# A change to a kernel

A Trainium2 kernel in Tile for eight cores. Each change is traced through the code before it is run; then its result is given, and at the end why.

## The inputs

From the reference program:

~~~python
kernel_name = 'mk_cond_resid_d2_seqx_r2_7f5997'
_drawn_inputs = setup_float32
def setup_float32(seed: int=0):
    np.random.seed(seed)
    _w = jnp.asarray
    def _rec_inputs():
        import jax
        import jax.numpy as jnp
        _rk = jax.random.key(0)
        x = -0.000125 + 0.9999 * jax.random.normal(jax.random.fold_in(_rk, 1), (8, 512, 512), jnp.float32)
        _lenS = 512 - jax.random.randint(jax.random.fold_in(_rk, 7), (8,), 0, max(1, 512 // 4) + 1, jnp.int32)
        _lenS2 = 512 - jax.random.randint(jax.random.fold_in(_rk, 8), (8,), 0, max(1, 512 // 4) + 1, jnp.int32)
        cond_1024 = 0.00513981 + 1.0024 * jax.random.normal(jax.random.fold_in(_rk, 11), (8, 512), jnp.float32)
        return (x, cond_1024)
    x, cond_1024 = _rec_inputs()
    def _L0_cond_setup():
        import jax, jax.numpy as jnp
        import numpy as np
        IN_FEATURES = 512
        OUT_FEATURES = 512
        BATCH = 32
        SEQ = 512
        EPS = 1e-08
        key = jax.random.key(0)
        k1, k2, k3 = jax.random.split(key, 3)
        Efou = jax.random.normal(k1, (BATCH, SEQ, IN_FEATURES), dtype=jnp.float32)
        y = jax.random.normal(k2, (BATCH, IN_FEATURES), dtype=jnp.float32)
        weight = jax.random.normal(k3, (IN_FEATURES, OUT_FEATURES), dtype=jnp.float32)
        return {'Efou': Efou, 'y': y, 'weight': weight}
    _L0_cond_all = _L0_cond_setup()
    _L0_cond_in = {k: v for k, v in _L0_cond_all.items() if k in ('weight',)}
    del _L0_cond_all
    def _L1_cond_setup():
        import jax, jax.numpy as jnp
        import numpy as np
        EPS = 1e-08
        key = jax.random.key(0)
        ks = jax.random.split(key, 8)
        B, S, D, H = (8, 1024, 512, 512)
        scale = 1.0 / np.sqrt(D)
        return {'input_seq': jax.random.normal(ks[0], (B, S, D), dtype=jnp.float32), 'initial_hidden': jax.random.normal(ks[1], (B, H), dtype=jnp.float32), 'W_f': jax.random.normal(ks[2], (H, D), dtype=jnp.float32) * scale, 'b_f': jnp.zeros((H,), dtype=jnp.float32), 'W_i': jax.random.normal(ks[3], (H, D), dtype=jnp.float32) * scale, 'b_i': jnp.zeros((H,), dtype=jnp.float32), 'W_h': jax.random.normal(ks[4], (H, D), dtype=jnp.float32) * scale, 'b_h': jnp.zeros((H,), dtype=jnp.float32)}
    _L1_cond_all = _L1_cond_setup()
    _L1_cond_in = {k: v for k, v in _L1_cond_all.items() if k in ('W_f', 'b_f', 'W_i', 'b_i', 'W_h', 'b_h')}
    del _L1_cond_all
    return {'x': x, 'cond_1024': cond_1024, 'L0_cond_weight': _L0_cond_in['weight'], 'L1_cond_W_f': _L1_cond_in['W_f'], 'L1_cond_b_f': _L1_cond_in['b_f'], 'L1_cond_W_i': _L1_cond_in['W_i'], 'L1_cond_b_i': _L1_cond_in['b_i'], 'L1_cond_W_h': _L1_cond_in['W_h'], 'L1_cond_b_h': _L1_cond_in['b_h']}
def setup_float32(seed=0):
    import zlib
    import numpy as np
    out = dict(_drawn_inputs(seed))
    spreads = {'L1_cond_b_f': (0.0, 0.8), 'L1_cond_b_i': (0.0, 0.8), 'L1_cond_b_h': (0.0, 0.8)}
    factors = {'L1_cond_W_f': 6.228, 'L1_cond_W_i': 7.557, 'L1_cond_W_h': 4.47}
    for name, (base, spread) in spreads.items():
        noise = np.random.default_rng([zlib.crc32(name.encode()), seed]).standard_normal(out[name].shape)
        drawn = base * np.exp(spread * noise) if base else spread * noise
        out[name] = jnp.asarray(drawn.astype(out[name].dtype))
    for name, factor in factors.items():
        out[name] = (out[name] * factor).astype(out[name].dtype)
    return out
def setup_inputs():
    return {k: jnp.asarray(v).astype(jnp.bfloat16) for k, v in setup_float32(0).items()}
~~~

## The kernel

This version passes the check below.

~~~python
import math
from concourse import mybir
import concourse.bass as bass
from concourse.libnrt import (
    PhysicalAddress,
    get_dma_mask_from_physical,
    logical_to_physical_core_id,
)
ACT = mybir.ActivationFunctionType
OP = mybir.AluOpType
ET = mybir.EngineType
BF = mybir.dt.bfloat16
F32 = mybir.dt.float32
F16 = mybir.dt.float16
EPS = 1e-8
P = 128
S = 512
D = 512
HC = 256
NH = D // HC
CORES = 8
NT = D // P
WARM = 5
def input_shard_spec():
    b = ("core_a", "core_b", "hbm")
    gate = (None, ("core_b", "hbm"))
    return {
        "x": (b, None, None),
        "cond_1024": (b, None),
        "L1_cond_W_f": gate,
        "L1_cond_W_i": gate,
        "L1_cond_W_h": gate,
    }
def _target(arm):
    base = arm.logical - arm.logical % CORES
    return [
        logical_to_physical_core_id(base + r, arm.node_id_4, trn_type="TRN2")
        for r in range(CORES)
    ]
def kernel(tc, ins, outs):
    nc = tc.nc
    out = outs[0]
    x, cond, W = ins["x"], ins["cond_1024"], ins["L0_cond_weight"]
    gate_w = [ins["L1_cond_W_f"], ins["L1_cond_W_i"], ins["L1_cond_W_h"]]
    gate_b = [ins["L1_cond_b_f"], ins["L1_cond_b_i"], ins["L1_cond_b_h"]]
    V, A, G, T = nc.vector, nc.scalar, nc.gpsimd, nc.tensor
    with (
        tc.sbuf_pool(name="sb", bufs=1) as sb,
        tc.tile_pool(name="ps", bufs=1, space=bass.MemoryType.PSUM) as ps,
    ):
        def t(name, shape, dt=BF):
            return sb.tile(shape, dt, name=name)
        def bank(tag, bufs):
            def make(name, shape=(P, 512), dt=F32):
                return ps.tile(list(shape), dt, name=name, tag=tag, bufs=bufs)
            return make
        atile, gtile = bank("a", 4), bank("g", 4)
        small = t("small", [4 * NT, P])
        gn = t("gn", [P, 3, NH, P])
        xn = t("xn", [P, 4, D])
        wn = t("wn", [P, 4, D])
        xv = x[0].rearrange("(c p) i -> p c i", p=P)
        wv = W.rearrange("(k p) o -> p k o", p=P)
        pid = nc.sync.partition_id()
        row = pid // 4
        for g in range(3):
            gv = gate_w[g].rearrange("(a t p) q -> p t a q", a=NH, p=P)
            nc.sync.dma_start(out=gn[:, g], in_=gv[:, bass.ds(row, 1)].rearrange("p t a q -> p (t a) q"))
        for c in range(2):
            nc.sync.dma_start(out=xn[:, 2 * c : 2 * c + 2], in_=xv[:, 2 * c : 2 * c + 2])
        nc.scalar.dma_start(out=small[0:NT], in_=cond.rearrange("u (k q) -> (u k) q", q=P))
        for g in range(3):
            nc.scalar.dma_start(out=small[(g + 1) * NT : (g + 2) * NT], in_=gate_b[g].rearrange("(k q) -> k q", q=P))
        for k in range(4):
            nc.sync.dma_start(out=wn[:, k], in_=wv[:, k])
        ident = t("ident", [P, P])
        ones = t("ones", [P, 512])
        epsc = t("epsc", [P, 1], F32)
        epsq = t("epsq", [P, 1], F32)
        cb = t("cb", [P, 4 * NT], F32)
        ys = t("ys", [P, NT], F32)
        mine = [t(f"mine{hh}", [P, 3 * P]) for hh in range(NH)]
        every = [t(f"every{hh}", [P, CORES, 3 * P]) for hh in range(NH)]
        xT = t("xT", [P, 4, S])
        ws = t("ws", [P, 4, D])
        wsq = t("wsq", [P, 4, D])
        dl = t("dl", [P, NT], F32)
        dd = t("dd", [P, NT], F32)
        x1T = t("x1T", [P, 4, S])
        x1m = t("x1m", [P, 2, S])
        dh0 = t("dh0", [P, NT, P])
        big = [[t(f"big{hh}{pr}", [P, CORES, 2, HC]) for pr in range(2)] for hh in range(NH)]
        res = [[t(f"res{hh}{pr}", [P, 2, HC]) for pr in range(2)] for hh in range(NH)]
        H = [
            dict(
                f=t(f"f{n}", [P, S], F32),
                i=t(f"i{n}", [P, S], F32),
                s=t(f"s{n}", [P, S], F32),
                F=t(f"F{n}", [P, S], F32),
                lg=t(f"lg{n}", [P, S], F32),
                lF=t(f"lF{n}", [P, S], F32),
                pre=t(f"pre{n}", [P, S + 1], F32),
                gi=t(f"gi{n}", [P, S]),
                ic=t(f"ic{n}", [P, S]),
                icg=t(f"icg{n}", [P, S]),
                er=t(f"er{n}", [P, S]),
                ep=t(f"ep{n}", [P, S]),
                rn=t(f"rn{n}", [P, S]),
                hid=t(f"hid{n}", [P, S]),
            )
            for n in range(NT)
        ]
        pieces = [(hh, pr) for hh in range(NH) for pr in range(2)]
        with (
            tc.collective(
                replica_groups=[list(range(CORES))],
                shared_outs=[e[:] for e in every] + [big[hh][pr][:] for hh, pr in pieces],
                sems=NH + len(pieces),
            ) as cc,
            tc.manual_schedule(engines={ET.PE, ET.Activation, ET.DVE, ET.Pool}),
        ):
            A.preload_act_table_set("natural_log_exp_and_others")
            G.memset(ident[:], 0.0)
            G.affine_select(out=ident[:], in_=ident[:], compare_op=OP.not_equal, fill=1.0, base=0, pattern=[[-1, P]], channel_multiplier=1)
            V.memset(ones[:], 1.0)
            V.memset(epsc[:], EPS)
            V.memset(epsq[:], EPS * EPS)
            for n in range(NT):
                V.memset(H[n]["pre"][:, 0:1], 0.0)
            warm = gtile("warm")
            def warmup(n):
                for _ in range(n):
                    T.matmul(warm[:], ones[:, 0:P], ones[:], start=True, stop=True)
            warmup(WARM)
            cbp = gtile("cbp", (P, 4 * NT), BF)
            T.transpose(cbp[:], small[:], ident[0 : 4 * NT, 0 : 4 * NT])
            V.tensor_copy(cb[:], cbp[:])
            V.tensor_scalar(ys[:], cbp[:, 0:NT], 1.0 / math.sqrt(D), None, OP.mult)
            for hh in range(NH):
                mp = gtile(f"mp{hh}", (P, 3 * P), BF)
                for g in range(3):
                    T.transpose(mp[:, g * P : (g + 1) * P], gn[:, g, hh], ident[:])
                V.tensor_copy(mine[hh][:], mp[:])
                cc.remote_dma_broadcast_einops(every[hh][:], mine[hh][:], remote_sem=cc.sems[hh], repeat="R p f -> S p R f")
            for hh in range(NH):
                cc.wait_inc(cc.sems[hh], 16, acquire=[every[hh][:]])
            for k in range(4):
                xp = gtile(f"xp{k}", (P, 512), BF)
                for c in range(4):
                    T.transpose(xp[:, c * P : (c + 1) * P], xn[:, c, k * P : (k + 1) * P], ident[:])
                (V.tensor_copy if k % 2 == 0 else A.copy)(xT[:, k, :], xp[:])
            for n in range(NT):
                V.tensor_scalar(dh0[:, n], ident[:], cb[:, n : n + 1], None, OP.mult)
            x1p = [atile(f"x1p{o}") for o in range(4)]
            vps = gtile("vps")
            for k in range(4):
                V.tensor_scalar(ws[:, k], wn[:, k], ys[:, k : k + 1], None, OP.mult)
                if k % 2 == 0:
                    A.activation(wsq[:, k], wn[:, k], ACT.Square, scale=ys[:, k : k + 1])
                else:
                    V.tensor_tensor(wsq[:, k], ws[:, k], ws[:, k], OP.mult)
                for o in range(4):
                    if k == 3 and o == 2:
                        for v in range(4):
                            for q in range(4):
                                T.matmul(vps[:, v : v + 1], wsq[:, q, v * P : (v + 1) * P], ones[:, 0:1], start=(q == 0), stop=(q == 3))
                    T.matmul(x1p[o][:], ws[:, k, o * P : (o + 1) * P], xT[:, k, :], start=(k == 0), stop=(k == 3))
            A.activation(dl[:], vps[:, 0:NT], ACT.Ln, bias=epsc[:])
            A.activation(dd[:], dl[:], ACT.Exp, scale=-0.5)
            for o in (1, 3):
                A.activation(x1m[:, o // 2], x1p[o][:], ACT.Identity, scale=dd[:, o : o + 1])
            for o in range(4):
                if o % 2 == 0:
                    V.scalar_tensor_tensor(x1T[:, o], x1p[o][:], dd[:, o : o + 1], xT[:, o], OP.mult, OP.add)
                else:
                    V.tensor_tensor(x1T[:, o], x1m[:, o // 2], xT[:, o], OP.add)
            def gate(p, g, n, ks):
                hh, ht = divmod(n, 2)
                for k in ks:
                    T.matmul(p[:], every[hh][:, ht * 4 + k, g * P : (g + 1) * P], x1T[:, k], start=(k == 0), stop=(k == 3))
            def bias(g, n):
                return cb[:, (g + 1) * NT + n : (g + 1) * NT + n + 1]
            def sigmoid(p, g, n):
                A.activation(H[n]["fi"[g]][:], p[:], ACT.Sigmoid, bias=bias(g, n))
            def sums(n, eng):
                h = H[n]
                eng.tensor_tensor(h["s"][:], h["f"][:], h["i"][:], OP.add)
                V.scalar_tensor_tensor(h["F"][:], h["i"][:], EPS, h["f"][:], OP.mult, OP.add)
            def logs(n):
                h = H[n]
                A.activation(h["lg"][:], h["s"][:], ACT.Ln, bias=epsc[:])
                A.activation(h["lF"][:], h["F"][:], ACT.Ln, bias=epsq[:])
                V.tensor_tensor_scan(h["pre"][:, 1:], h["lF"][:], h["lg"][:], 0.0, OP.add, OP.subtract)
            def cand(n):
                h = H[n]
                cp = atile(f"cp{n}")
                gate(cp, 2, n, range(4))
                return cp
            def cand_dve(n, cp):
                h = H[n]
                V.scalar_tensor_tensor(h["ic"][:], cp[:], bias(2, n), h["i"][:], OP.add, OP.mult)
            def inv(n):
                h = H[n]
                A.activation(h["gi"][:], h["lg"][:], ACT.Exp, scale=-1.0)
                V.tensor_tensor(h["icg"][:], h["ic"][:], h["gi"][:], OP.mult)
            def decay(n):
                h = H[n]
                A.activation(h["er"][:], h["pre"][:, 0:S], ACT.Exp, scale=-1.0, bias=h["pre"][:, S : S + 1])
                V.tensor_tensor(h["rn"][:], h["icg"][:], h["er"][:], OP.mult)
            def carry(n):
                h = H[n]
                A.activation(h["ep"][:], h["pre"][:, 1:], ACT.Exp)
            def hidden(n, pr):
                h = H[n]
                lo, hi = pr * 2 * P, (pr + 1) * 2 * P
                start = h["hid"][:, lo - 1 : lo] if pr else 0.0
                V.tensor_tensor_scan(h["hid"][:, lo:hi], h["rn"][:, lo:hi], ones[:, lo:hi], start, OP.add, OP.mult)
            def out_piece(hh, pr, eng):
                op = atile(f"op{hh}{pr}", (P, 2, HC))
                for j in range(2):
                    sl = slice((2 * pr + j) * P, (2 * pr + j + 1) * P)
                    for ht in range(2):
                        n = 2 * hh + ht
                        oc = op[:, j, ht * P : (ht + 1) * P]
                        T.matmul(oc, x1T[:, n, sl], ident[:], start=(ht == 0), stop=False)
                        T.matmul(oc, H[n]["ep"][:, sl], dh0[:, n], start=False, stop=False)
                        T.matmul(oc, H[n]["hid"][:, sl], ident[:], start=False, stop=(ht == 1))
                eng(res[hh][pr][:], op[:])
                n = 2 * hh + pr
                for arm in tc.SwitchCoreId([ET.Pool], n=512):
                    if arm.logical % CORES == 0:
                        continue
                    phys = _target(arm)
                    to = PhysicalAddress.from_phys(phys[0], node_id=arm.node_id_4)
                    cc.remote_dma(
                        big[hh][pr][:, arm.logical % CORES],
                        res[hh][pr][:],
                        remote_sem=cc.sems[NH + n],
                        pid=to.pnc,
                        routing_id=to.rid,
                        dma_engine_mask=get_dma_mask_from_physical(int(arm) % 128, phys[0]),
                    )
            A.preload_act_table_set("sigmoid_and_others")
            gp = [gtile(f"gp{n}{g}") for n in range(2) for g in range(2)]
            for k in range(2):
                for m in range(4):
                    gate(gp[m], m % 2, m // 2, [k])
            for n in range(2):
                for g in range(2):
                    gate(gp[2 * n + g], g, n, (2, 3))
            for m in range(4):
                sigmoid(gp[m], m % 2, m // 2)
            sums(0, V)
            sums(1, V)
            cps = [cand(0), cand(1)]
            A.preload_act_table_set("natural_log_exp_and_others")
            cand_dve(0, cps[0])
            logs(0)
            cand_dve(1, cps[1])
            logs(1)
            inv(0)
            decay(0)
            inv(1)
            decay(1)
            carry(0)
            carry(1)
            gq = [gtile(f"gp{n}{g}") for n in (2, 3) for g in range(2)]
            for m in range(4):
                gate(gq[m], m % 2, 2 + m // 2, range(4))
            cps = [cand(2)]
            hidden(0, 0)
            hidden(1, 0)
            out_piece(0, 0, V.tensor_copy)
            cps.append(cand(3))
            hidden(0, 1)
            hidden(1, 1)
            out_piece(0, 1, V.tensor_copy)
            A.preload_act_table_set("sigmoid_and_others")
            for m in range(4):
                sigmoid(gq[m], m % 2, 2 + m // 2)
            sums(2, G)
            sums(3, G)
            A.preload_act_table_set("natural_log_exp_and_others")
            cand_dve(2, cps[0])
            logs(2)
            cand_dve(3, cps[1])
            logs(3)
            inv(2)
            decay(2)
            inv(3)
            decay(3)
            carry(2)
            carry(3)
            hidden(2, 0)
            hidden(3, 0)
            out_piece(1, 0, A.copy)
            hidden(2, 1)
            hidden(3, 1)
            out_piece(1, 1, A.copy)
            for arm in tc.SwitchCoreId([ET.Pool, ET.SP], n=512):
                if arm.logical % CORES:
                    continue
                phys = _target(arm)
                inc = sum(bin(get_dma_mask_from_physical(q, phys[0])).count("1") for q in phys[1:])
                for n, (hh, pr) in enumerate(pieces):
                    view = out[:, pr * 2 * P : (pr + 1) * 2 * P, hh * HC : (hh + 1) * HC].rearrange("b (c p) o -> p b c o", p=P)
                    nc.sync.dma_start(out=view[:, 0], in_=res[hh][pr][:])
                    cc.wait_inc(cc.sems[NH + n], inc, acquire=[big[hh][pr][:]])
                    for c in range(2):
                        nc.sync.dma_start(out=view[:, 1:, c], in_=big[hh][pr][:, 1:, c])
~~~

## The check

Each version is built for the chip and then run in the instruction-level simulator with its race detector on. The run must end, and the outputs must be finite and agree with the reference within bounds. A version can fail by a data race, a semaphore race, a deadlock, NaN or inf, wrong values, a read of memory that it has not written, or a refusal by the build. The simulator fills memory that was never written with NaN and refuses most reads of bytes that still belong to an earlier tile. Tile gives a tile its slot at its first write; tiles of one tag take their slots in the order in which the code first writes them, while other ready work may be reordered; a deadlock over slots is found when the kernel is built.

## Change 1, to the kernel above

~~~diff
--- before.py
+++ after.py
@@ -12,6 +12,7 @@
 BF = mybir.dt.bfloat16
 F32 = mybir.dt.float32
 F16 = mybir.dt.float16
+GATES = ("L1_cond_W_f", "L1_cond_W_i", "L1_cond_W_h")
 EPS = 1e-8
 P = 128
 S = 512
@@ -20,17 +21,10 @@
 NH = D // HC
 CORES = 8
 NT = D // P
-WARM = 5
 def input_shard_spec():
     b = ("core_a", "core_b", "hbm")
-    gate = (None, ("core_b", "hbm"))
-    return {
-        "x": (b, None, None),
-        "cond_1024": (b, None),
-        "L1_cond_W_f": gate,
-        "L1_cond_W_i": gate,
-        "L1_cond_W_h": gate,
-    }
+    gate = (("core_a", "core_b"), "hbm")
+    return {"x": (b, None, None), "cond_1024": (b, None), **{w: gate for w in GATES}}
 def _target(arm):
     base = arm.logical - arm.logical % CORES
     return [
@@ -41,7 +35,7 @@
     nc = tc.nc
     out = outs[0]
     x, cond, W = ins["x"], ins["cond_1024"], ins["L0_cond_weight"]
-    gate_w = [ins["L1_cond_W_f"], ins["L1_cond_W_i"], ins["L1_cond_W_h"]]
+    gate_w = [ins[w] for w in GATES]
     gate_b = [ins["L1_cond_b_f"], ins["L1_cond_b_i"], ins["L1_cond_b_h"]]
     V, A, G, T = nc.vector, nc.scalar, nc.gpsimd, nc.tensor
     with (
@@ -55,32 +49,29 @@
                 return ps.tile(list(shape), dt, name=name, tag=tag, bufs=bufs)
             return make
         atile, gtile = bank("a", 4), bank("g", 4)
-        small = t("small", [4 * NT, P])
-        gn = t("gn", [P, 3, NH, P])
+        crow = t("crow", [NT, P])
+        brow = t("brow", [3 * NT, P])
+        gn = t("gn", [P, 3, 2 * P])
         xn = t("xn", [P, 4, D])
         wn = t("wn", [P, 4, D])
         xv = x[0].rearrange("(c p) i -> p c i", p=P)
         wv = W.rearrange("(k p) o -> p k o", p=P)
-        pid = nc.sync.partition_id()
-        row = pid // 4
+        nc.sync.dma_start(out=xn[:, 0:2], in_=xv[:, 0:2])
+        nc.sync.dma_start(out=crow[:], in_=cond.rearrange("u (k q) -> (u k) q", q=P))
+        nc.sync.dma_start(out=xn[:, 2:4], in_=xv[:, 2:4])
         for g in range(3):
-            gv = gate_w[g].rearrange("(a t p) q -> p t a q", a=NH, p=P)
-            nc.sync.dma_start(out=gn[:, g], in_=gv[:, bass.ds(row, 1)].rearrange("p t a q -> p (t a) q"))
-        for c in range(2):
-            nc.sync.dma_start(out=xn[:, 2 * c : 2 * c + 2], in_=xv[:, 2 * c : 2 * c + 2])
-        nc.scalar.dma_start(out=small[0:NT], in_=cond.rearrange("u (k q) -> (u k) q", q=P))
-        for g in range(3):
-            nc.scalar.dma_start(out=small[(g + 1) * NT : (g + 2) * NT], in_=gate_b[g].rearrange("(k q) -> k q", q=P))
-        for k in range(4):
-            nc.sync.dma_start(out=wn[:, k], in_=wv[:, k])
+            nc.sync.dma_start(out=gn[:, g], in_=gate_w[g][:, :])
+        for ks in (slice(0, 1), slice(1, 2), slice(2, 4)):
+            nc.sync.dma_start(out=wn[:, ks], in_=wv[:, ks])
         ident = t("ident", [P, P])
         ones = t("ones", [P, 512])
         epsc = t("epsc", [P, 1], F32)
         epsq = t("epsq", [P, 1], F32)
-        cb = t("cb", [P, 4 * NT], F32)
+        h0 = t("h0", [P, NT], F32)
+        cb = t("cb", [P, 3 * NT], F32)
         ys = t("ys", [P, NT], F32)
-        mine = [t(f"mine{hh}", [P, 3 * P]) for hh in range(NH)]
-        every = [t(f"every{hh}", [P, CORES, 3 * P]) for hh in range(NH)]
+        mine = [t(f"mine{g}", [P, 2 * P]) for g in range(3)]
+        every = [t(f"every{g}", [P, CORES, 2 * P]) for g in range(3)]
         xT = t("xT", [P, 4, S])
         ws = t("ws", [P, 4, D])
         wsq = t("wsq", [P, 4, D])
@@ -89,8 +80,11 @@
         x1T = t("x1T", [P, 4, S])
         x1m = t("x1m", [P, 2, S])
         dh0 = t("dh0", [P, NT, P])
-        big = [[t(f"big{hh}{pr}", [P, CORES, 2, HC]) for pr in range(2)] for hh in range(NH)]
-        res = [[t(f"res{hh}{pr}", [P, 2, HC]) for pr in range(2)] for hh in range(NH)]
+        pieces = [(hh, st) for hh in range(NH) for st in range(4)]
+        big = [t(f"big{n}", [P, CORES, HC]) for n in range(len(pieces))]
+        res = [t(f"res{n}", [P, HC]) for n in range(len(pieces))]
+        rT = [t(f"rT{hh}", [P, 4, HC]) for hh in range(NH)]
+        tri = t("tri", [P, P])
         H = [
             dict(
                 f=t(f"f{n}", [P, S], F32),
@@ -106,67 +100,78 @@
                 er=t(f"er{n}", [P, S]),
                 ep=t(f"ep{n}", [P, S]),
                 rn=t(f"rn{n}", [P, S]),
-                hid=t(f"hid{n}", [P, S]),
             )
             for n in range(NT)
         ]
-        pieces = [(hh, pr) for hh in range(NH) for pr in range(2)]
         with (
             tc.collective(
                 replica_groups=[list(range(CORES))],
-                shared_outs=[e[:] for e in every] + [big[hh][pr][:] for hh, pr in pieces],
-                sems=NH + len(pieces),
+                shared_outs=[b[:] for b in every + big],
+                sems=3 + len(pieces),
             ) as cc,
             tc.manual_schedule(engines={ET.PE, ET.Activation, ET.DVE, ET.Pool}),
         ):
             A.preload_act_table_set("natural_log_exp_and_others")
             G.memset(ident[:], 0.0)
             G.affine_select(out=ident[:], in_=ident[:], compare_op=OP.not_equal, fill=1.0, base=0, pattern=[[-1, P]], channel_multiplier=1)
+            for g in range(3):
+                G.dma_start(out=brow[g * NT : (g + 1) * NT], in_=gate_b[g].rearrange("(k q) -> k q", q=P))
             V.memset(ones[:], 1.0)
             V.memset(epsc[:], EPS)
             V.memset(epsq[:], EPS * EPS)
             for n in range(NT):
                 V.memset(H[n]["pre"][:, 0:1], 0.0)
+            G.affine_select(out=tri[:], in_=ones[:, 0:P], compare_op=OP.is_ge, fill=0.0, base=0, pattern=[[1, P]], channel_multiplier=-1)
             warm = gtile("warm")
             def warmup(n):
                 for _ in range(n):
                     T.matmul(warm[:], ones[:, 0:P], ones[:], start=True, stop=True)
-            warmup(WARM)
-            cbp = gtile("cbp", (P, 4 * NT), BF)
-            T.transpose(cbp[:], small[:], ident[0 : 4 * NT, 0 : 4 * NT])
-            V.tensor_copy(cb[:], cbp[:])
-            V.tensor_scalar(ys[:], cbp[:, 0:NT], 1.0 / math.sqrt(D), None, OP.mult)
-            for hh in range(NH):
-                mp = gtile(f"mp{hh}", (P, 3 * P), BF)
-                for g in range(3):
-                    T.transpose(mp[:, g * P : (g + 1) * P], gn[:, g, hh], ident[:])
-                V.tensor_copy(mine[hh][:], mp[:])
-                cc.remote_dma_broadcast_einops(every[hh][:], mine[hh][:], remote_sem=cc.sems[hh], repeat="R p f -> S p R f")
-            for hh in range(NH):
-                cc.wait_inc(cc.sems[hh], 16, acquire=[every[hh][:]])
-            for k in range(4):
+            def x_tile(k):
                 xp = gtile(f"xp{k}", (P, 512), BF)
                 for c in range(4):
                     T.transpose(xp[:, c * P : (c + 1) * P], xn[:, c, k * P : (k + 1) * P], ident[:])
                 (V.tensor_copy if k % 2 == 0 else A.copy)(xT[:, k, :], xp[:])
-            for n in range(NT):
-                V.tensor_scalar(dh0[:, n], ident[:], cb[:, n : n + 1], None, OP.mult)
+            def share(g, eng):
+                mp = atile(f"mp{g}", (P, 2 * P), BF)
+                for k in range(2):
+                    T.transpose(mp[:, k * P : (k + 1) * P], gn[:, g, k * P : (k + 1) * P], ident[:])
+                eng(mine[g][:], mp[:])
+                cc.remote_dma_broadcast_einops(every[g][:], mine[g][:], remote_sem=cc.sems[g], repeat="R p f -> S p R f")
+            warmup(7)
+            x_tile(0)
+            ccp = atile("ccp", (P, NT), BF)
+            T.transpose(ccp[:], crow[:], ident[0:NT, 0:NT])
+            V.tensor_scalar(ys[:], ccp[:], 1.0 / math.sqrt(D), None, OP.mult)
+            V.tensor_copy(h0[:], ccp[:])
+            share(0, A.copy)
+            x_tile(1)
+            share(1, A.copy)
+            share(2, A.copy)
+            for g in range(3):
+                cc.wait_inc(cc.sems[g], 16, acquire=[every[g][:]])
             x1p = [atile(f"x1p{o}") for o in range(4)]
             vps = gtile("vps")
             for k in range(4):
                 V.tensor_scalar(ws[:, k], wn[:, k], ys[:, k : k + 1], None, OP.mult)
-                if k % 2 == 0:
+                if k < 2:
                     A.activation(wsq[:, k], wn[:, k], ACT.Square, scale=ys[:, k : k + 1])
                 else:
                     V.tensor_tensor(wsq[:, k], ws[:, k], ws[:, k], OP.mult)
+                if k == 3:
+                    for v in range(4):
+                        for q in range(4):
+                            T.matmul(vps[:, v : v + 1], wsq[:, q, v * P : (v + 1) * P], ones[:, 0:1], start=(q == 0), stop=(q == 3))
                 for o in range(4):
-                    if k == 3 and o == 2:
-                        for v in range(4):
-                            for q in range(4):
-                                T.matmul(vps[:, v : v + 1], wsq[:, q, v * P : (v + 1) * P], ones[:, 0:1], start=(q == 0), stop=(q == 3))
                     T.matmul(x1p[o][:], ws[:, k, o * P : (o + 1) * P], xT[:, k, :], start=(k == 0), stop=(k == 3))
+                if k < 2:
+                    x_tile(k + 2)
+            cbp = gtile("cbp", (P, 3 * NT), BF)
+            T.transpose(cbp[:], brow[:], ident[0 : 3 * NT, 0 : 3 * NT])
+            for n in range(NT):
+                V.tensor_scalar(dh0[:, n], ident[:], h0[:, n : n + 1], None, OP.mult)
             A.activation(dl[:], vps[:, 0:NT], ACT.Ln, bias=epsc[:])
             A.activation(dd[:], dl[:], ACT.Exp, scale=-0.5)
+            V.tensor_copy(cb[:], cbp[:])
             for o in (1, 3):
                 A.activation(x1m[:, o // 2], x1p[o][:], ACT.Identity, scale=dd[:, o : o + 1])
             for o in range(4):
@@ -175,21 +180,27 @@
                 else:
                     V.tensor_tensor(x1T[:, o], x1m[:, o // 2], xT[:, o], OP.add)
             def gate(p, g, n, ks):
-                hh, ht = divmod(n, 2)
                 for k in ks:
-                    T.matmul(p[:], every[hh][:, ht * 4 + k, g * P : (g + 1) * P], x1T[:, k], start=(k == 0), stop=(k == 3))
+                    w = every[g][:, 2 * n + k // 2, (k % 2) * P : (k % 2 + 1) * P]
+                    T.matmul(p[:], w, x1T[:, k], start=(k == 0), stop=(k == 3))
             def bias(g, n):
-                return cb[:, (g + 1) * NT + n : (g + 1) * NT + n + 1]
+                return cb[:, g * NT + n : g * NT + n + 1]
             def sigmoid(p, g, n):
                 A.activation(H[n]["fi"[g]][:], p[:], ACT.Sigmoid, bias=bias(g, n))
-            def sums(n, eng):
-                h = H[n]
-                eng.tensor_tensor(h["s"][:], h["f"][:], h["i"][:], OP.add)
-                V.scalar_tensor_tensor(h["F"][:], h["i"][:], EPS, h["f"][:], OP.mult, OP.add)
-            def logs(n):
-                h = H[n]
-                A.activation(h["lg"][:], h["s"][:], ACT.Ln, bias=epsc[:])
-                A.activation(h["lF"][:], h["F"][:], ACT.Ln, bias=epsq[:])
+            def sums(n, pool=False):
+                h = H[n]
+                if pool:
+                    G.tensor_tensor(h["s"][:], h["f"][:], h["i"][:], OP.add)
+                    V.scalar_tensor_tensor(h["F"][:], h["i"][:], EPS, h["f"][:], OP.mult, OP.add)
+                else:
+                    V.scalar_tensor_tensor(h["s"][:], h["f"][:], EPS, h["i"][:], OP.add, OP.add)
+                    V.scalar_tensor_tensor(h["F"][:], h["s"][:], EPS, h["f"][:], OP.mult, OP.add)
+            def logs(n, pool=False):
+                h = H[n]
+                A.activation(h["lg"][:], h["s"][:], ACT.Ln, bias=epsc[:] if pool else 0.0)
+                A.activation(h["lF"][:], h["F"][:], ACT.Ln, bias=epsq[:] if pool else 0.0)
+            def prefix(n):
+                h = H[n]
                 V.tensor_tensor_scan(h["pre"][:, 1:], h["lF"][:], h["lg"][:], 0.0, OP.add, OP.subtract)
             def cand(n):
                 h = H[n]
@@ -202,109 +213,102 @@
             def inv(n):
                 h = H[n]
                 A.activation(h["gi"][:], h["lg"][:], ACT.Exp, scale=-1.0)
-                V.tensor_tensor(h["icg"][:], h["ic"][:], h["gi"][:], OP.mult)
+                (G if n % 2 == 0 else V).tensor_tensor(h["icg"][:], h["ic"][:], h["gi"][:], OP.mult)
             def decay(n):
                 h = H[n]
                 A.activation(h["er"][:], h["pre"][:, 0:S], ACT.Exp, scale=-1.0, bias=h["pre"][:, S : S + 1])
+            def weigh(n):
+                h = H[n]
                 V.tensor_tensor(h["rn"][:], h["icg"][:], h["er"][:], OP.mult)
             def carry(n):
                 h = H[n]
                 A.activation(h["ep"][:], h["pre"][:, 1:], ACT.Exp)
-            def hidden(n, pr):
-                h = H[n]
-                lo, hi = pr * 2 * P, (pr + 1) * 2 * P
-                start = h["hid"][:, lo - 1 : lo] if pr else 0.0
-                V.tensor_tensor_scan(h["hid"][:, lo:hi], h["rn"][:, lo:hi], ones[:, lo:hi], start, OP.add, OP.mult)
-            def out_piece(hh, pr, eng):
-                op = atile(f"op{hh}{pr}", (P, 2, HC))
-                for j in range(2):
-                    sl = slice((2 * pr + j) * P, (2 * pr + j + 1) * P)
-                    for ht in range(2):
-                        n = 2 * hh + ht
-                        oc = op[:, j, ht * P : (ht + 1) * P]
-                        T.matmul(oc, x1T[:, n, sl], ident[:], start=(ht == 0), stop=False)
-                        T.matmul(oc, H[n]["ep"][:, sl], dh0[:, n], start=False, stop=False)
-                        T.matmul(oc, H[n]["hid"][:, sl], ident[:], start=False, stop=(ht == 1))
-                eng(res[hh][pr][:], op[:])
-                n = 2 * hh + pr
+            def turn(hh, rt, ht):
+                n = 2 * hh + ht
+                for st in range(4):
+                    T.transpose(rt[:, st, ht * P : (ht + 1) * P], H[n]["rn"][:, st * P : (st + 1) * P], ident[:])
+            def out_tile(hh, st):
+                op = atile(f"op{hh}{st}", (P, HC))
+                for ht in range(2):
+                    n = 2 * hh + ht
+                    oc = op[:, ht * P : (ht + 1) * P]
+                    T.matmul(oc, x1T[:, n, st * P : (st + 1) * P], ident[:], start=(ht == 0), stop=False)
+                    T.matmul(oc, H[n]["ep"][:, st * P : (st + 1) * P], dh0[:, n], start=False, stop=False)
+                for k in range(st + 1):
+                    T.matmul(op[:], (tri if k == st else ones)[:, 0:P], rT[hh][:, k], start=False, stop=(k == st))
+                return op
+            def send(n, eng, op):
+                eng(res[n][:], op[:])
                 for arm in tc.SwitchCoreId([ET.Pool], n=512):
                     if arm.logical % CORES == 0:
                         continue
                     phys = _target(arm)
                     to = PhysicalAddress.from_phys(phys[0], node_id=arm.node_id_4)
                     cc.remote_dma(
-                        big[hh][pr][:, arm.logical % CORES],
-                        res[hh][pr][:],
-                        remote_sem=cc.sems[NH + n],
+                        big[n][:, arm.logical % CORES],
+                        res[n][:],
+                        remote_sem=cc.sems[3 + n],
                         pid=to.pnc,
                         routing_id=to.rid,
                         dma_engine_mask=get_dma_mask_from_physical(int(arm) % 128, phys[0]),
                     )
+            def finish(hh, evac, engs):
+                rt = atile(f"rt{hh}", (P, 4, HC), BF)
+                turn(hh, rt, 0)
+                weigh(2 * hh + 1)
+                turn(hh, rt, 1)
+                for pr in range(2):
+                    evac(rT[hh][:, 2 * pr : 2 * pr + 2], rt[:, 2 * pr : 2 * pr + 2])
+                    for st in (2 * pr, 2 * pr + 1):
+                        send(4 * hh + st, engs[st], out_tile(hh, st))
             A.preload_act_table_set("sigmoid_and_others")
-            gp = [gtile(f"gp{n}{g}") for n in range(2) for g in range(2)]
-            for k in range(2):
-                for m in range(4):
-                    gate(gp[m], m % 2, m // 2, [k])
+            def chain(a, b, cps):
+                A.preload_act_table_set("natural_log_exp_and_others")
+                logs(a)
+                logs(b, True)
+                cand_dve(a, cps[0])
+                cand_dve(b, cps[1])
+                prefix(a)
+                prefix(b)
+                inv(a)
+                inv(b)
+                decay(a)
+                decay(b)
+                weigh(a)
+                carry(a)
+                carry(b)
+            gp = [gtile(f"gp{n}{g}") for g in range(2) for n in range(2)]
+            for k in range(4):
+                for n in range(2):
+                    gate(gp[n], 0, n, [k])
             for n in range(2):
-                for g in range(2):
-                    gate(gp[2 * n + g], g, n, (2, 3))
+                gate(gp[2 + n], 1, n, range(4))
             for m in range(4):
-                sigmoid(gp[m], m % 2, m // 2)
-            sums(0, V)
-            sums(1, V)
+                sigmoid(gp[m], m // 2, m % 2)
+            sums(0)
+            sums(1, True)
             cps = [cand(0), cand(1)]
-            A.preload_act_table_set("natural_log_exp_and_others")
-            cand_dve(0, cps[0])
-            logs(0)
-            cand_dve(1, cps[1])
-            logs(1)
-            inv(0)
-            decay(0)
-            inv(1)
-            decay(1)
-            carry(0)
-            carry(1)
+            chain(0, 1, cps)
             gq = [gtile(f"gp{n}{g}") for n in (2, 3) for g in range(2)]
             for m in range(4):
                 gate(gq[m], m % 2, 2 + m // 2, range(4))
             cps = [cand(2)]
-            hidden(0, 0)
-            hidden(1, 0)
-            out_piece(0, 0, V.tensor_copy)
+            finish(0, V.tensor_copy, [V.tensor_copy] * 4)
             cps.append(cand(3))
-            hidden(0, 1)
-            hidden(1, 1)
-            out_piece(0, 1, V.tensor_copy)
             A.preload_act_table_set("sigmoid_and_others")
             for m in range(4):
                 sigmoid(gq[m], m % 2, 2 + m // 2)
-            sums(2, G)
-            sums(3, G)
-            A.preload_act_table_set("natural_log_exp_and_others")
-            cand_dve(2, cps[0])
-            logs(2)
-            cand_dve(3, cps[1])
-            logs(3)
-            inv(2)
-            decay(2)
-            inv(3)
-            decay(3)
-            carry(2)
-            carry(3)
-            hidden(2, 0)
-            hidden(3, 0)
-            out_piece(1, 0, A.copy)
-            hidden(2, 1)
-            hidden(3, 1)
-            out_piece(1, 1, A.copy)
+            sums(2)
+            sums(3, True)
+            chain(2, 3, cps)
+            finish(1, V.tensor_copy, [A.copy, V.tensor_copy, A.copy, V.tensor_copy])
             for arm in tc.SwitchCoreId([ET.Pool, ET.SP], n=512):
                 if arm.logical % CORES:
                     continue
                 phys = _target(arm)
                 inc = sum(bin(get_dma_mask_from_physical(q, phys[0])).count("1") for q in phys[1:])
-                for n, (hh, pr) in enumerate(pieces):
-                    view = out[:, pr * 2 * P : (pr + 1) * 2 * P, hh * HC : (hh + 1) * HC].rearrange("b (c p) o -> p b c o", p=P)
-                    nc.sync.dma_start(out=view[:, 0], in_=res[hh][pr][:])
-                    cc.wait_inc(cc.sems[NH + n], inc, acquire=[big[hh][pr][:]])
-                    for c in range(2):
-                        nc.sync.dma_start(out=view[:, 1:, c], in_=big[hh][pr][:, 1:, c])
+                for n, (hh, st) in enumerate(pieces):
+                    view = out[:, st * P : (st + 1) * P, hh * HC : (hh + 1) * HC].rearrange("b p o -> p b o")
+                    nc.sync.dma_start(out=view[:, 0], in_=res[n][:])
+                    cc.wait_inc(cc.sems[3 + n], inc, acquire=[big[n][:]])
+                    nc.sync.dma_start(out=view[:, 1:], in_=big[n][:, 1:])
~~~

### Trace

1. The hunks in order.
   - `GATES`; `WARM` dropped; gate sharding moves from dim 1 only to dim 0 by `core_a, core_b` and dim 1 by `hbm`.
   - `small` becomes `crow` [4,128] and `brow` [12,128]; `gn` becomes [P,3,256]; loads are regrouped and `pid`, `row` go.
   - `cb` shrinks to 12 columns and `h0` is new; `mine`/`every` go per gate; `big`/`res` go to 8 pieces; `rT` and `tri` are new; `hid` goes.
   - Semaphores go from 6 to 11.
   - Three bias DMAs on Pool; `tri` by `affine_select`.
   - `x_tile`, `share` (tag a), a reordered front, `vps` moved, `cbp` late.
   - `gate` and `bias` indices; `sums`, `logs`, `prefix`, `weigh`; Pool multiply in `inv`.
   - The hidden scan becomes `turn`, `rt` (tag a), triangular matmuls, `op` [P,256] and `send`.
   - `chain`, `finish`, and an output loop over 8 pieces.

2. Weight layout. Is rank 2n + k//2 the holder of rows n and column half k//2? The old code took `pid // 4` as the leading coordinate and indexed peers as `ht * 4 + k`, so rank runs core_a, core_b, hbm with hbm fastest, and the old 128-column shard fixes core_b times hbm at 4. Axis sizes are not printed; 2,2,2 fits both the old shapes and the new [128,256] shard. Rank r then holds row tile r//2 and half r%2. `share` puts column block k of that half transposed at `k * P`, so `mine` is [d, h]. For n=3, k=2: `every[g][:, 7, 0:128]`, which is row tile 3, columns 256 to 383, paired with `x1T[:, 2]`. For n=0, k=1: rank 0, columns 128 to 255. Both match.

3. Small operands. `ccp` is [128,4] from `crow` with a 4 by 4 identity; `cbp` is [128,12] with a 12 by 12 one. Both counts are even, as the Trainium skill's PSUM page requires for 2-byte transposes to land at their own addresses. `bias(g,n)` reads column 4g+n, and `brow` row 4g+n holds that block of gate g. Maximum is 11. `h0` is written before `dh0`, and `cb` before the first sigmoid.

4. Front pipeline. Is every `xT` block written before its matmul? Blocks 0 and 1 come from `x_tile(0)` and `x_tile(1)`; trip k=0 ends with `x_tile(2)`, trip 1 with `x_tile(3)`; trip 2 reads block 2 and trip 3 block 3. `wsq` 0 and 1 come from Activation, 2 and 3 from DVE; all four precede `vps` in code. DVE order in trip 0 is `ws` 0, then the xp2 copy, which waits on PE's k=0 matmuls; those need only `ws` 0 and `xT` 0. No cycle arises.

5. Tag g, four banks. First writes: warm 0, xp0 1, xp1 2, xp2 3, xp3 reuses one after warm, then vps, cbp, gp00, gp10, gp01, gp11. Although `vps` is created before the loop, its first write follows xp3. The last four gp tiles need vps and cbp released: `dl` reads vps and the `cb` copy reads cbp, neither depending on a gate matmul. The gq tiles wait only for the first four sigmoids, which precede `chain`.

6. Tag a. ccp, mp0, mp1, mp2 fill four; x1p0..3 follow their evacuations. cp0 and cp1 follow x1p releases. Then cp2, rt0, op00, op01, op02, op03, cp3. Could cp2, held until the second `chain`, and rt0 starve the ops? Two banks remain after `cand_dve` frees cp0 and cp1, and ops rotate through these. rt0's last evacuation is queued on DVE after the op01 copy, and op01 needs only `rT` 0 and 1. op02 then has `rT` 2. cp3 finds a bank after an op copy. In the second half cp2 and cp3 are freed by `cand_dve` before rt1. The slot order contains no cycle.

7. Output accumulation. `op` is one padded bank. The ht=0 matmul with start clears the bank's bits and writes columns 0:128; `ep` adds. ht=1 has start False on columns 128:256, whose bits are clear, so it overwrites, then `ep` adds. The 256-column triangle matmuls then find all bits set and add. This is the skill's idiom of one `first_mm` per bank with disjoint columns. For st=0 only k=0 runs with stop; for st=3, k=0..2 use `ones` and k=3 `tri`.

8. Is the triangle oriented correctly? `affine_select` keeps 1 where j - p >= 0, so tri[p, j] is 1 for source p at or before output j. With lhsT = tri, out[j] sums p <= j, the inclusive sum the old scan gave. `rt` holds rn transposed at `[st, ht*P]`, filling exactly 2048 bytes. `rn` of the even tile is written by `chain`, and that of the odd by `weigh(2 * hh + 1)` before `turn(hh, rt, 1)`. Products are finite, so the zeros in `tri` make no NaN.

9. Arithmetic. Without Pool, s = f + EPS + i and F = s*EPS + f = f(1+EPS) + i*EPS + EPS², against the old i*EPS + f + EPS²; only a relative 1e-8 differs. The logs then take bias 0. Tiles 1 and 3 use `True` in both `sums` and `logs`; tiles 0 and 2 use neither, so EPS is never doubled or lost.

10. Pool. `G`'s compute reads only SBUF: ident, ones, f, i, ic, gi. Pool order is the identity, bias DMAs, tri, broadcasts, then later sums and sends. Can a blocked send stall what it needs? Sends of half 0 need `res` 0..3, which need `inv(0)` on Pool, earlier in order. `sums(3, True)` and `inv(2)` come after those sends, and nothing in half 0 needs them. All three broadcasts precede all three waits in code.

11. Semaphores. Gate g uses `sems[g]` on three distinct ones with 16, still eight senders to one destination each. Piece n = 4*hh + st uses `sems[3 + n]`, 3 to 10 of 11, with the receiver enumerating pieces in that same order. The expected sum per piece comes from the same masks as each single send. The lowering of `remote_dma` is not printed.

12. Final views. `view[:, 0]` is [128,256], as is `res[n]`; `view[:, 1:]` is [128,7,256], as is `big[n][:, 1:]`. Slot 0 of `big` is never read. The eight regions of `out` are disjoint. No surviving line names `hid`, `small`, `row` or `WARM`.

13. Space. `big` stays at 32768 bytes, `every` at 12288, `res` at 4096; `rT` adds 4096 and `hid` removes 4096. Growth is negligible.

14. No fault was found. The riskiest new access is the tag-a sequence around `rt` with cp2 live; it closes because `evac` of the second pair waits only on op01's copy and two other banks keep rotating. The other risk is unprinted axis sizes, which the shapes support. The forecast is a pass.

Verdict before the run: it passes the check (chance of passing: 85 in 100).

### Result

The version passed the check.

## Why change 1 passed

A near version deadlocked:

~~~text
concourse.bass_interp.DeadlockException: Deadlock detected!
Tile x1p3_271 (needed by I-278, InstMatmult from kernel.py::164) is waiting for a slot of tag 'a' of pool 'ps' (bufs=4); all of that tag's slots are held by ccp_241, x1p0_268, x1p1_269, x1p2_270.
If the tiles on a line above must be live at the same time, raise bufs= for their tag or give some of them another tag.
Core 0, ins I-280, InstMatmult from kernel.py::132 deadlocked waiting for instruction I-278, InstMatmult from kernel.py::164 to start in instruction I-280
Core 0, ins I-281, InstMatmult from kernel.py::132 deadlocked waiting for instruction I-280, InstMatmult from kernel.py::132 to start in instruction I-281
[cut]
~~~

From that version to this one:

~~~diff
--- before.py
+++ after.py
@@ -143,4 +143,5 @@
             T.transpose(ccp[:], crow[:], ident[0:NT, 0:NT])
             V.tensor_scalar(ys[:], ccp[:], 1.0 / math.sqrt(D), None, OP.mult)
+            V.tensor_copy(h0[:], ccp[:])
             share(0, A.copy)
             x_tile(1)
@@ -167,5 +168,4 @@
             cbp = gtile("cbp", (P, 3 * NT), BF)
             T.transpose(cbp[:], brow[:], ident[0 : 3 * NT, 0 : 3 * NT])
-            V.tensor_copy(h0[:], ccp[:])
             for n in range(NT):
                 V.tensor_scalar(dh0[:, n], ident[:], h0[:, n : n + 1], None, OP.mult)
~~~

The change could most easily have broken at the reuse of `ccp`'s bank. `ccp`, `mp0`, `mp1` and `mp2` fill the four slots of tag "a", and the four `x1p` tiles take those slots in turn at their k=0 matmuls. `ccp` has two readers, the `ys` scaling and `V.tensor_copy(h0[:], ccp[:])`. In the passing version both stand before `share(0, A.copy)`, so DVE is done with `ccp` without needing any `x1p` matmul, and all four tiles get slots.

The near version placed that copy after the k loop, just before `dh0`. DVE under the manual schedule works in code order, so the copy stood behind the `xp2` evacuation of `x_tile(2)`. That evacuation needs PE transposes queued after the k=0 `x1p3` matmul, which needs `ccp`'s slot.

The message states this: `x1p3_271` waits while `ccp_241`, `x1p0_268`, `x1p1_269` and `x1p2_270` hold the tag, and I-280 waits for I-278. Counted from the line numbers of the second diff, line 164 is the `x1p` matmul and line 132 is the transpose in `x_tile`; the one queued next on PE is that of `x_tile(2)`. The DVE leg comes from the code.

The deciding rule, from the message and Tile's slot handling, is that a tile keeps its slot until its last reader has run. Such a build yields no program, so nothing reaches a chip.

The trace in hindsight. The forecast was right, but the deciding release was not named. Step 4 is false where it says the k=0 matmuls "need only `ws` 0 and `xT` 0": they are also the first writes of `x1p0` to `x1p3` and need four slots of tag "a", one of them `ccp`'s. Step 6 gives the correct order and says the tiles "follow their evacuations", without locating the `h0` copy on DVE. Step 14 names `rt` with `cp2` as riskiest; the near run broke at `ccp` instead. Step 11's "one destination each" is false of the senders: each core's broadcast pushes to all eight cores and adds 2 to every receiver's semaphore, so the eight senders together bring each one to 16. Step 2's axis sizes and step 11's lowering rested on unprinted lines; the pass bears both out in the simulator.

To carry over. When PSUM tiles share a tag under a manual schedule, find each tile's last reader and check that no instruction ahead of it on its engine's queue depends on the tile that is waiting for the slot.
